# Re-slotting the step schedule: table transposes spread over the step, last table doubling split in two, accumulator start, upper parts and norm inverse moved

A Trainium2 kernel in raw Bass, reviewed for correctness before it was run.

## The reference

~~~python
import numpy as np
import jax
import jax.numpy as jnp
def _softmax(x, axis=-1):
    return jax.nn.softmax(x, axis=axis)
def _gelu(x):
    return jax.nn.gelu(x, approximate=True)
def _silu(x):
    return jax.nn.silu(x)
def _sigmoid(x):
    return jax.nn.sigmoid(x)
def _layernorm(x, axis=-1, eps=1e-05):
    m = jnp.mean(x, axis=axis, keepdims=True)
    v = jnp.var(x, axis=axis, keepdims=True)
    return (x - m) / jnp.sqrt(v + eps)
def _scatter_add(tgt, idx, src, axis=0):
    return tgt.at[idx].add(src)
def _segment_sum(src, seg, n):
    return jax.ops.segment_sum(src, seg, n)
kernel_name = 'mk_adj_resnorm_d1_adj_r2_c1aaba'
def setup_inputs(seed: int=0):
    np.random.seed(seed)
    _w = jnp.asarray
    def _rec_inputs():
        import jax
        import jax.numpy as jnp
        _gk = jax.random.key(seed)
        x = -0.003407 + 1.001 * jax.random.normal(jax.random.fold_in(_gk, 1), (32, 256, 64), jnp.float32)
        _a = jax.random.bernoulli(jax.random.fold_in(_gk, 2), 0.0625, (32, 256, 256))
        _a = jnp.logical_or(_a, jnp.swapaxes(_a, -1, -2))
        _a = jnp.logical_or(_a, jnp.eye(256, dtype=bool))
        _af = _a.astype(jnp.float32)
        adj = _af
        return (x, adj)
    x, adj = _rec_inputs()
    def _L0_gnn_setup():
        import jax, jax.numpy as jnp
        import numpy as np
        B, N, DIN, DOUT = (8, 128, 64, 64)
        AVG_D_LOG = 4.86
        EPS = 1e-05
        NEG_BIG = 1000000000.0
        N_AGG, N_SCALE = (4, 3)
        def _pna_forward(x, adj, W_pre, b_pre, W_post, b_post):
            n = adj.shape[1]
            h_i = jnp.broadcast_to(x[:, :, None, :], (x.shape[0], n, n, x.shape[-1]))
            h_j = jnp.broadcast_to(x[:, None, :, :], (x.shape[0], n, n, x.shape[-1]))
            h_cat = jnp.concatenate([h_i, h_j], axis=-1)
            h_mod = jnp.einsum('bnme,ed->bnmd', h_cat, W_pre) + b_pre
            deg = adj.sum(-1)
            deg_safe = jnp.maximum(deg, 1.0)[..., None]
            mask = (adj > 0)[..., None]
            s1 = jnp.einsum('bnm,bnmd->bnd', adj, h_mod)
            mean = s1 / deg_safe
            s2 = jnp.einsum('bnm,bnmd->bnd', adj, h_mod * h_mod)
            var = jax.nn.relu(s2 / deg_safe - mean * mean)
            std = jnp.sqrt(var + EPS)
            mx = jnp.max(jnp.where(mask, h_mod, -NEG_BIG), axis=2)
            mn = jnp.min(jnp.where(mask, h_mod, NEG_BIG), axis=2)
            m = jnp.concatenate([mean, mx, mn, std], axis=-1)
            log_deg = jnp.log(deg + 1.0)[..., None]
            amp = m * (log_deg / AVG_D_LOG)
            att = m * (AVG_D_LOG / jnp.maximum(log_deg, EPS))
            m_all = jnp.concatenate([m, amp, att], axis=-1)
            m_cat = jnp.concatenate([x, m_all], axis=-1)
            return jnp.einsum('bne,ed->bnd', m_cat, W_post) + b_post
        key = jax.random.key(seed)
        k1, k2, k3, k4, k5, k6 = jax.random.split(key, 6)
        inp = jax.random.normal(k1, (B, N, DIN), dtype=jnp.float32)
        adj = jax.random.randint(k2, (B, N, N), 0, 2).astype(jnp.float32)
        W_pre = jax.random.normal(k3, (2 * DIN, DIN), dtype=jnp.float32) / np.sqrt(2 * DIN)
        b_pre = jnp.zeros((DIN,), dtype=jnp.float32)
        post_in = (N_AGG * N_SCALE + 1) * DIN
        W_post = jax.random.normal(k4, (post_in, DOUT), dtype=jnp.float32) / np.sqrt(post_in)
        b_post = jnp.zeros((DOUT,), dtype=jnp.float32)
        return {'input': inp, 'adj': adj, 'W_pre': W_pre, 'b_pre': b_pre, 'W_post': W_post, 'b_post': b_post}
    _L0_gnn_all = _L0_gnn_setup()
    _L0_gnn_in = {k: v for k, v in _L0_gnn_all.items() if k in ('W_pre', 'b_pre', 'W_post', 'b_post')}
    del _L0_gnn_all
    return {'x': x, 'adj': adj, 'L0_gnn_W_pre': _L0_gnn_in['W_pre'], 'L0_gnn_b_pre': _L0_gnn_in['b_pre'], 'L0_gnn_W_post': _L0_gnn_in['W_post'], 'L0_gnn_b_post': _L0_gnn_in['b_post']}
def reference(x, adj, L0_gnn_W_pre, L0_gnn_b_pre, L0_gnn_W_post, L0_gnn_b_post):
    import jax
    import jax.numpy as jnp
    def _L0_gnn_ref(input, adj, W_pre, b_pre, W_post, b_post):
        import jax, jax.numpy as jnp
        import numpy as np
        B, N, DIN, DOUT = (8, 128, 64, 64)
        AVG_D_LOG = 4.86
        EPS = 1e-05
        NEG_BIG = 1000000000.0
        N_AGG, N_SCALE = (4, 3)
        def _pna_forward(x, adj, W_pre, b_pre, W_post, b_post):
            n = adj.shape[1]
            h_i = jnp.broadcast_to(x[:, :, None, :], (x.shape[0], n, n, x.shape[-1]))
            h_j = jnp.broadcast_to(x[:, None, :, :], (x.shape[0], n, n, x.shape[-1]))
            h_cat = jnp.concatenate([h_i, h_j], axis=-1)
            h_mod = jnp.einsum('bnme,ed->bnmd', h_cat, W_pre) + b_pre
            deg = adj.sum(-1)
            deg_safe = jnp.maximum(deg, 1.0)[..., None]
            mask = (adj > 0)[..., None]
            s1 = jnp.einsum('bnm,bnmd->bnd', adj, h_mod)
            mean = s1 / deg_safe
            s2 = jnp.einsum('bnm,bnmd->bnd', adj, h_mod * h_mod)
            var = jax.nn.relu(s2 / deg_safe - mean * mean)
            std = jnp.sqrt(var + EPS)
            mx = jnp.max(jnp.where(mask, h_mod, -NEG_BIG), axis=2)
            mn = jnp.min(jnp.where(mask, h_mod, NEG_BIG), axis=2)
            m = jnp.concatenate([mean, mx, mn, std], axis=-1)
            log_deg = jnp.log(deg + 1.0)[..., None]
            amp = m * (log_deg / AVG_D_LOG)
            att = m * (AVG_D_LOG / jnp.maximum(log_deg, EPS))
            m_all = jnp.concatenate([m, amp, att], axis=-1)
            m_cat = jnp.concatenate([x, m_all], axis=-1)
            return jnp.einsum('bne,ed->bnd', m_cat, W_post) + b_post
        return _pna_forward(input, adj, W_pre, b_pre, W_post, b_post)
    x = _layernorm(x + _L0_gnn_ref(x, adj, L0_gnn_W_pre, L0_gnn_b_pre, L0_gnn_W_post, L0_gnn_b_post), axis=-1)
    return x
_drawn_inputs = setup_inputs
def setup_inputs(seed=0):
    import zlib
    import numpy as np
    out = dict(_drawn_inputs(seed))
    spreads = {'L0_gnn_b_pre': (0.0, 0.1), 'L0_gnn_b_post': (0.0, 0.1)}
    factors = {}
    for name, (base, spread) in spreads.items():
        noise = np.random.default_rng([zlib.crc32(name.encode()), seed]).standard_normal(out[name].shape)
        drawn = base * np.exp(spread * noise) if base else spread * noise
        out[name] = jnp.asarray(drawn.astype(out[name].dtype))
    for name, factor in factors.items():
        out[name] = (out[name] * factor).astype(out[name].dtype)
    return out
~~~

## The kernel before

This version passed the check below.

~~~python
from contextlib import ExitStack
import numpy as np
import concourse.bass as bass
from concourse import mybir
F32 = mybir.dt.float32
F32R = mybir.dt.float32r
BF16 = mybir.dt.bfloat16
ALU = mybir.AluOpType
ACT = mybir.ActivationFunctionType
AX = mybir.AxisListType
P = 128
B, N, D = 32, 256, 64
H = N // P
K = 5
S = 2 ** K
ROWS = 2 * S
TILES = P // ROWS
GH = -(-P // K)
G = H * GH
R = G // TILES
PAD = GH * K
RH = R // H
FILLS = R // 2
TFILLS = -(-R // 4)
J = 3
AVG_D_LOG = 4.86
EPS = 1e-05
EMPTY = -1e9
CH = 4
CHUNKS = B // CH
T_SLOTS = (4, 6, 7, 8, 9, 10, 11)
HOT_SLOTS = (1, 1, 1, 0, 1, 1, 1, 1, 2, 1, 1, 1, 1)
STATS = 9
STORE_LAG = 6
DEG_SMALL = 4
LOOP_FIRST, UNROLL = 8, 4
LOOP_TRIPS = (B - LOOP_FIRST) // UNROLL
def constants():
    sign = np.zeros((P, RH, TILES, 2, S), np.float32)
    for g in range(GH):
        for i in range(min(K, P - K * g)):
            for s in range(S):
                sign[K * g + i, g // TILES, g % TILES, :, s] = 1.0 if s >> i & 1 else -1.0
    bias = np.array([[1.0 - bin(s % S).count("1")] for s in range(P)], np.float32)
    return np.eye(P, dtype=np.float32), sign.reshape(P, -1), bias
def pna_layer(nc, x, adj, w_pre, b_pre, w_post, b_post, ident_in, sign_in, bias_in, out):
    with ExitStack() as ctx:
        def sb(name, shape, dt=F32):
            return ctx.enter_context(nc.sbuf_tensor(name, shape, dt))
        def sem(name):
            return ctx.enter_context(nc.semaphore(name))
        ident = sb("ident", [P, P])
        sign_f = sb("sign_f", [P, RH, P])
        sign = sb("sign", [P, RH, P], BF16)
        hot_bias = sb("hot_bias", [P, 1])
        w_pq = sb("w_pq", [D + 1, 2 * D])
        w_qq = sb("w_qq", [D, 2 * D])
        w_pT = sb("w_pT", [D, D + 1])
        w_fold = sb("w_fold", [D, 2, J, D])
        w_sum = sb("w_sum", [D, J, D])
        w_x = sb("w_x", [D + 1, J, D])
        w_x0 = sb("w_x0", [D + 1, D])
        w_ms = sb("w_ms", [P, J, D])
        w_mx = sb("w_mx", [P, J, D])
        w_mean = sb("w_mean", [P, 3, J])
        adj_all = sb("adj_all", [P, 2, CH, H, N])
        deg = sb("deg", [P, B * H])
        deg1 = sb("deg1", [P, B * H])
        deg_safe = sb("deg_safe", [P, B * H])
        deg_inv = sb("deg_inv", [P, B * H])
        deg_part = sb("deg_part", [P, B * H])
        scaler = sb("scaler", [P, B * H, 2])
        x_in = [sb(f"x_in{i}", [P, H, D]) for i in range(2)]
        adj_in = [sb(f"adj_in{i}", [P, H, N]) for i in range(2)]
        adjT = [sb(f"adjT{i}", [P, H, N]) for i in range(2)]
        mask = [sb(f"mask{i}", [P, H, N], BF16) for i in range(2)]
        xT = [sb(f"xT{i}", [D + 1, H, PAD]) for i in range(4)]
        pq = [sb(f"pq{i}", [P, H, 3, D]) for i in range(2)]
        table = [sb(f"table{i}", [P, G, S]) for i in range(2)]
        parts = [sb(f"parts{i}", [P, G, 2, S]) for i in range(2)]
        tableT = [sb(f"tableT{i}", [P, R, P], F32R) for i in range(2)]
        hot = [sb(f"hot{i}", [P, R, N], F32R) for i in range(2)]
        acc = [sb(f"acc{i}", [P, 2, 2, N]) for i in range(2)]
        folded = sb("folded", [P, 2, N])
        best = [sb(f"best{i}", [P, N]) for i in range(2)]
        uv = [sb(f"uv{i}", [P, H, 2, D]) for i in range(2)]
        pool_a = sb("pool_a", [P, H, D])
        pool_b = sb("pool_b", [P, H, D])
        pool_c = sb("pool_c", [P, H, D])
        var = [sb(f"var{i}", [P, H, D]) for i in range(2)]
        ms = [sb(f"ms{i}", [P, H, 2, D]) for i in range(2)]
        msT = [sb(f"msT{i}", [P, H, P]) for i in range(4)]
        z = [sb(f"z{i}", [P, H, J, D]) for i in range(2)]
        zs = sb("zs", [P, H, 2, D])
        y1 = sb("y1", [P, H, D])
        y = [sb(f"y_out{i}", [P, H, D]) for i in range(2)]
        y_sq = sb("y_sq", [P, H, D])
        sumsq = sb("sumsq", [P, 2, H])
        root = sb("root", [P, 2, H])
        rstd = sb("rstd", [P, 2, H])
        result = [sb(f"result{i}", [P, H, D]) for i in range(2)]
        eps_col = sb("eps_col", [P, 1])
        ps_main = [ctx.enter_context(nc.psum_tensor(f"ps_main{i}", [P, 2, 2, N], F32)) for i in range(2)]
        ps_hot = [ctx.enter_context(nc.psum_tensor(f"ps_hot{i}", [P, 2, N], F32)) for i in range(2)]
        ps_fold = (ps_hot[0][0:D, 0, 0:D + 1], ps_hot[1][0:D + 1, 0, 0:J * D])
        ps_a = ctx.enter_context(nc.psum_tensor("ps_a", [P, 4 * P], F32))
        ps_b = ctx.enter_context(nc.psum_tensor("ps_b", [P, 4 * P], F32))
        s_const = sem("early_constants_loaded")
        s_const_late = sem("late_constants_loaded")
        s_x = [sem(f"x_loaded{i}") for i in range(2)]
        s_adj = [sem(f"adj_loaded{i}") for i in range(2)]
        s_all = [sem(f"adj_chunk_loaded{i}") for i in range(2)]
        s_out = [sem(f"stored{i}") for i in range(2)]
        s_fill = sem("fills_done")
        s_setup = sem("setup_step")
        s_setup_pe = sem("setup_pe")
        s_signs = sem("signs_ready")
        s_deg = sem("deg_step")
        s_log = sem("log_ready")
        s_adjT_ps = sem("adjT_in_psum")
        s_xT_ps = sem("xT_in_psum")
        s_q_ps = sem("q_in_psum")
        s_pq_ps = sem("pq_in_psum")
        s_tabT_ps = sem("tableT_in_psum")
        s_hot_ps = sem("hot_in_psum")
        s_sum_ps = sem("sums_in_psum")
        s_msT_ps = sem("msT_in_psum")
        s_z_ps = sem("z_in_psum")
        s_round = sem("round_in_psum")
        s_adjT = sem("adjT_ready")
        s_xT = sem("xT_ready")
        s_p = sem("p_ready")
        s_pq = sem("pq_ready")
        s_tabT = sem("tableT_ready")
        s_hot = sem("hot_ready")
        s_uv = sem("uv_ready")
        s_std = sem("std_ready")
        s_msT = sem("msT_ready")
        s_acc0 = sem("acc_started")
        s_z = sem("z_copied")
        s_sq = sem("sumsq_ready")
        s_root = sem("root_ready")
        s_tab = sem("table_step")
        s_upper = sem("upper_parts_ready")
        s_acc = sem("acc_step")
        s_fold = sem("fold_step")
        s_rstd = sem("rstd_ready")
        s_go_x = sem("go_x_transposes")
        s_go_mask = sem("go_mask")
        s_go_var = sem("go_var")
        s_mask = sem("mask_ready")
        s_lower = sem("lower_parts_ready")
        s_stat = sem("stats_step")
        s_y = sem("y_step")
        s_res = sem("result_ready")
        def wait(eng, s, value):
            if not isinstance(value, int) or value > 0:
                eng.wait_ge(s, value)
        def half(b, c):
            return 8 * b + (16 - 8 * (c % 2))
        def hot_fills(f):
            return range(sum(HOT_SLOTS[:f]), sum(HOT_SLOTS[:f + 1]))
        def at(s, n):
            return isinstance(s, int) and s == n
        def steps(eng, one_step):
            def has(s):
                return "".join(n for i, n in enumerate("PQMZ") if 0 <= s - i < B)
            for s in range(LOOP_FIRST):
                one_step(s, s % 4, has(s))
            with eng.Fori(0, LOOP_TRIPS) as i:
                for u in range(UNROLL):
                    one_step(UNROLL * i + (LOOP_FIRST + u), u, "PQMZ")
            for s in range(B, B + 3):
                one_step(s, s % 4, has(s))
        x_rows = x.rearrange("b (p t) d -> b p t d", t=H)
        adj_rows = adj.rearrange("b (p t) m -> b p t m", t=H)
        out_rows = out.rearrange("b (p t) d -> b p t d", t=H)
        post = w_post[D:, :].rearrange("(j k d) o -> k d j o", j=J, k=4)
        EARLY, LATE = 6, 9
        FILLED = 13
        SET_UP = 21
        DEG_FIRST = 1 + DEG_SMALL
        DEG_ALL = CHUNKS + 2 * DEG_SMALL
        block = ctx.enter_context(nc.Block())
        @block.sync
        def _(sp):
            def load(b, c):
                wait(sp, s_adjT_ps, b - 1)
                sp.dma_start(adj_in[c % 2][:], adj_rows[b]).then_inc(s_adj[c % 2], 16)
                wait(sp, s_xT_ps, b - 1)
                sp.dma_start(x_in[c % 2][:], x_rows[b]).then_inc(s_x[c % 2], 16)
            early = [
                (ident[:], ident_in),
                (w_qq[:, 0:D], w_pre[D:2 * D, :]), (w_pq[0:D, 0:D], w_pre[0:D, :]),
                (w_pq[0:D, D:2 * D], w_pre[D:2 * D, :]), (w_pq[D:D + 1, 0:D], b_pre.rearrange("(a d) -> a d", a=1)),
                (hot_bias[:], bias_in),
            ]
            late = [
                (sign_f[:].rearrange("p r c -> p (r c)"), sign_in),
                (w_x0[0:D, :], w_post[0:D, :]), (w_x0[D:D + 1, :], b_post.rearrange("(a d) -> a d", a=1)),
                (w_ms[0:D, :, :], post[0]), (w_ms[D:2 * D, :, :], post[3]),
                (w_mx[0:D, :, :], post[1]), (w_mx[D:2 * D, :, :], post[2]),
                (w_fold[:, 0, :, :], post[1]), (w_fold[:, 1, :, :], post[2]),
            ]
            assert (len(early), len(late)) == (EARLY, LATE)
            def load_chunk(c):
                if c >= 2:
                    sp.wait_ge(s_deg, 1 if c == 2 else 1 + DEG_SMALL + c - 2)
                sp.dma_start(adj_all[:, c % 2], adj_rows[CH * c:CH * c + CH].rearrange("b p t m -> p b t m")) \
                    .then_inc(s_all[c % 2], 16)
            sp.dma_start(*early[0]).then_inc(s_const, 16)
            load(0, 0)
            for dst, src in early[1:]:
                sp.dma_start(dst, src).then_inc(s_const, 16)
            sp.dma_start(*late[0]).then_inc(s_const_late, 16)
            load_chunk(0)
            load(1, 1)
            for dst, src in late[1:]:
                sp.dma_start(dst, src).then_inc(s_const_late, 16)
            for c in range(1, CHUNKS):
                load_chunk(c)
                if c in (3, 5):
                    load((c + 1) // 2, (c + 1) // 2)
            def store(b, c):
                wait(sp, s_res, b + 1)
                sp.dma_start(out_rows[b], result[c % 2][:]).then_inc(s_out[c % 2], 16)
            for b in range(UNROLL, 2 * UNROLL):
                load(b, b % 4)
                if b >= STORE_LAG:
                    store(b - STORE_LAG, (b - STORE_LAG) % 4)
            with sp.Fori(0, B // UNROLL - 2) as i:
                for u in range(UNROLL):
                    load(UNROLL * i + (2 * UNROLL + u), u)
                    store(UNROLL * i + (2 * UNROLL + u - STORE_LAG), (u - STORE_LAG) % 4)
            for b in range(B - STORE_LAG, B):
                store(b, b % 4)
            for c in range(2):
                sp.wait_ge(s_out[c], 16 * B // 2)
        @block.tensor
        def _(pe):
            def fold_p():
                pe.transpose(ps_fold[0], w_pq[:, 0:D], ident[0:D + 1, 0:D + 1]).then_inc(s_setup_pe, 1)
                pe.wait_ge(s_setup, 2)
                pe.matmul(ps_fold[1], w_pT[:], w_sum[:].rearrange("d j o -> d (j o)"), start=True, stop=True) \
                    .then_inc(s_setup_pe, 1)
            def adj_transposes(b, c):
                wait(pe, s_adj[c % 2], half(b, c))
                wait(pe, s_pq, b)
                wait(pe, s_tabT, TFILLS * (b - 1))
                for k in range(H):
                    for t in range(H):
                        last = pe.transpose(ps_a[:, (k * H + t) * P:(k * H + t + 1) * P],
                                            adj_in[c % 2][:, t, k::H], ident[:])
                last.then_inc(s_adjT_ps, 1)
            def x_transposes(b, c):
                wait(pe, s_x[c % 2], half(b, c))
                wait(pe, s_adjT, b + 1)
                pe.sem_inc(s_go_x, 1)
                for t in range(H):
                    last = pe.transpose(ps_a[0:D, t * P:(t + 1) * P], x_in[c % 2][:, t, :], ident[:])
                last.then_inc(s_xT_ps, 1)
            def q_rows(b, c):
                wait(pe, s_xT, b + 1)
                wait(pe, s_msT, b - 1)
                wait(pe, s_uv, b)
                wait(pe, s_z, b - 2)
                pe.matmul(ps_b[:, 0:H * PAD], w_qq[:], xT[c % 4][0:D].rearrange("d t m -> d (t m)"),
                          start=True, stop=True).then_inc(s_q_ps, 1)
            def pq_nodes(b, c):
                wait(pe, s_xT, b + 1)
                wait(pe, s_tabT, TFILLS * (b - 1) + 1)
                for t in range(H):
                    last = pe.matmul(ps_a[:, t * P:(t + 1) * P], xT[c % 4][:, t, 0:P], w_pq[:], start=True, stop=True)
                last.then_inc(s_pq_ps, 1)
            def hot_rows(b, c, f):
                wait(pe, s_hot, FILLS * b + f - 1)
                for r in range(2 * f, 2 * f + 2):
                    last = pe.matmul(ps_hot[(c + f) % 2][:, r % 2, :], sign[:, r % RH, :], mask[c % 2][:, r // RH, :],
                                     start=True, stop=True)
                last.then_inc(s_hot_ps, 1)
            def table_transposes(b, c, f, has):
                wait(pe, s_lower, H * b + (1 if 4 * (f + 1) <= RH else H))
                if "P" in has:
                    if f == 0:
                        wait(pe, s_xT, b + 2)
                    elif f == 1:
                        wait(pe, s_pq, b + 2)
                wait(pe, s_tabT, TFILLS * b + f)
                for r in range(4 * f, min(4 * f + 4, R)):
                    last = pe.transpose(ps_a[:, (r % 4) * P:(r % 4 + 1) * P],
                                        parts[c % 2][:, TILES * r:TILES * r + TILES].rearrange("p g a s -> p (g a s)"),
                                        ident[:])
                last.then_inc(s_tabT_ps, 1)
            def neighbour_sums(b, c):
                wait(pe, s_adjT, b + 1)
                wait(pe, s_pq, b + 1)
                wait(pe, s_msT, b)
                wait(pe, s_tab, K * (b + 1))
                for t in range(H):
                    for k in range(H):
                        last = pe.matmul(ps_b[:, t * P:(t + 1) * P], adjT[c % 2][:, k, t * P:(t + 1) * P],
                                         pq[c % 2][:, k, 1:3, :].rearrange("p a d -> p (a d)"),
                                         start=(k == 0), stop=(k == H - 1))
                last.then_inc(s_sum_ps, 1)
            def look_up(b, c, f):
                if f == 2:
                    wait(pe, s_acc0, b + 1)
                elif f > 2:
                    wait(pe, s_acc, (FILLS - 1) * b + f - 2)
                else:
                    wait(pe, s_acc, (FILLS - 1) * (b - 1) + FILLS - 2 + f)
                wait(pe, s_hot, FILLS * b + f + 1)
                if f % 2 == 0:
                    wait(pe, s_tabT, TFILLS * b + f // 2 + 1)
                for r in range(2 * f, 2 * f + 2):
                    for j in range(TILES):
                        rows = slice(ROWS * j, ROWS * (j + 1))
                        last = pe.matmul(ps_main[(c + f) % 2][:, j, r % 2, :], tableT[c % 2][rows, r, :],
                                         hot[c % 2][rows, r, :], start=True, stop=True)
                last.then_inc(s_round, 1)
            def ms_transposes(b, c, has):
                wait(pe, s_std, b + 1)
                if "P" in has:
                    wait(pe, s_tab, K * (b + 2))
                wait(pe, s_uv, b + 1)
                wait(pe, s_z, b - 1)
                for t in range(H):
                    last = pe.transpose(ps_b[:, t * P:(t + 1) * P], ms[c % 2][:, t].rearrange("p a d -> p (a d)"), ident[:])
                last.then_inc(s_msT_ps, 1)
            def z_nodes(b, c, t, has):
                if t == 0:
                    wait(pe, s_z, b)
                    wait(pe, s_msT, min(b + 2, B) if isinstance(b, int) else b + 2)
                    if "Q" in has:
                        wait(pe, s_uv, b + 3)
                    wait(pe, s_fold, 2 * (b + 1))
                zt = ps_b[:, t * J * D:(t + 1) * J * D]
                pe.matmul(zt, xT[c % 4][:, t, 0:P], w_x[:].rearrange("d j o -> d (j o)"), start=True, stop=False)
                pe.matmul(zt, msT[c % 4][:, t, :], w_ms[:].rearrange("d j o -> d (j o)"), start=False, stop=False)
                last = pe.matmul(zt, best[c % 2][:, t * P:(t + 1) * P], w_mx[:].rearrange("d j o -> d (j o)"),
                                 start=False, stop=True)
                if t == H - 1:
                    last.then_inc(s_z_ps, 1)
            def one_step(s, c, has):
                p, q, m, n = s, s - 1, s - 2, s - 3
                if at(s, 1):
                    pe.wait_ge(s_signs, 1)
                    pe.wait_ge(s_setup, 3)
                if at(s, 3):
                    pe.wait_ge(s_setup, SET_UP)
                for f in range(FILLS):
                    if "M" in has:
                        look_up(m, c - 2, f)
                    if "Q" in has and f in T_SLOTS:
                        table_transposes(q, c - 1, T_SLOTS.index(f), has)
                    if "Q" in has:
                        if f == 0:
                            wait(pe, s_mask, s)
                        if f == 1:
                            neighbour_sums(q, c - 1)
                        for i in hot_fills(f):
                            hot_rows(q, c - 1, i)
                    if "P" in has and f == 0:
                        adj_transposes(p, c)
                    if "Z" in has and f in (3, 4):
                        z_nodes(n, c - 3, f - 3, has)
                    if "P" in has and f == 2:
                        x_transposes(p, c)
                    if "P" in has and f == 5:
                        pq_nodes(p, c)
                        q_rows(p, c)
                    if "Q" in has and f == 12:
                        ms_transposes(q, c - 1, has)
                if at(s, 0):
                    fold_p()
            pe.wait_ge(s_const, 16 * EARLY)
            pe.wait_ge(s_fill, FILLED)
            steps(pe, one_step)
        @block.scalar
        def _(act):
            def adjT_copy(b, c):
                wait(act, s_adjT_ps, b + 1)
                wait(act, s_sum_ps, b - 1)
                wait(act, s_mask, b - 1)
                nc.scalar.activation(adjT[c % 2][:].rearrange("p k n -> p (k n)"), ps_a[:], ACT.Copy).then_inc(s_adjT, 1)
            def xT_copy(b, c):
                wait(act, s_xT_ps, b + 1)
                wait(act, s_z_ps, b - 3)
                nc.scalar.activation(xT[c % 4][0:D, :, 0:P], ps_a[0:D, 0:H * P].rearrange("p (t m) -> p t m", t=H),
                                     ACT.Copy).then_inc(s_xT, 1)
            def pq_copy(b, c):
                wait(act, s_pq_ps, b + 1)
                wait(act, s_sum_ps, b - 1)
                wait(act, s_stat, STATS * (b - 1))
                src = ps_a[:, 0:H * P].rearrange("p (t a d) -> p t a d", t=H, a=2)
                nc.scalar.activation(pq[c % 2][:, :, 0:2, :], src, ACT.Copy).then_inc(s_p, 1)
                nc.scalar.activation(pq[c % 2][:, :, 2, :], src[:, :, 1, :], ACT.Square).then_inc(s_pq, 1)
            def hot_copy(b, c, f):
                wait(act, s_hot_ps, FILLS * b + f + 1)
                if f == 0:
                    wait(act, s_round, FILLS * (b - 1))
                nc.scalar.activation(hot[c % 2][:, 2 * f:2 * f + 2, :], ps_hot[(c + f) % 2][:], ACT.Relu,
                                     bias=hot_bias[:, 0:1]).then_inc(s_hot, 1)
            def tableT_copy(b, c, f):
                wait(act, s_tabT_ps, TFILLS * b + f + 1)
                n = min(4, R - 4 * f)
                nc.scalar.activation(tableT[c % 2][:, 4 * f:4 * f + n, :],
                                     ps_a[:, 0:n * P].rearrange("p (r m) -> p r m", m=P), ACT.Copy).then_inc(s_tabT, 1)
            def uv_copy(b, c):
                wait(act, s_sum_ps, b + 1)
                wait(act, s_stat, STATS * (b - 1))
                for t in range(H):
                    last = nc.scalar.activation(uv[c % 2][:, t].rearrange("p a d -> p (a d)"), ps_b[:, t * P:(t + 1) * P],
                                                ACT.Copy, scale=deg_inv[:, bass.ds(H * b + t, 1)])
                last.then_inc(s_uv, 1)
            def std_root(b, c):
                wait(act, s_stat, STATS * (b + 1))
                nc.scalar.activation(ms[c % 2][:, :, 1, :], var[c % 2][:], ACT.Sqrt, bias=eps_col[:, 0:1]) \
                    .then_inc(s_std, 1)
            def msT_copy(b, c):
                wait(act, s_msT_ps, b + 1)
                wait(act, s_z_ps, b - 3)
                nc.scalar.activation(msT[c % 4][:].rearrange("p t n -> p (t n)"), ps_b[:, 0:H * P], ACT.Copy) \
                    .then_inc(s_msT, 1)
            def upper_parts(b, c, k):
                wait(act, s_tab, K * (b + 1))
                wait(act, s_tabT_ps, TFILLS * (b - 1))
                g = slice(GH * k, GH * (k + 1))
                nc.scalar.activation(parts[c % 2][:, g, 0, :].bitcast(F32R), table[c % 2][:, g, :], ACT.Copy) \
                    .then_inc(s_upper, 1)
            def start_acc(b, c):
                wait(act, s_round, FILLS * b + 1)
                wait(act, s_fold, 2 * (b - 1))
                nc.scalar.activation(acc[c % 2][:], ps_main[c % 2][:], ACT.Copy).then_inc(s_acc0, 1)
            def z_copy(b, c):
                wait(act, s_z_ps, b + 1)
                wait(act, s_y, 3 * (b - 1))
                nc.scalar.activation(z[c % 2][:].rearrange("p t j o -> p (t j o)"), ps_b[:, 0:H * J * D], ACT.Copy) \
                    .then_inc(s_z, 1)
            def square_sums(b, c):
                wait(act, s_y, 3 * (b + 1))
                wait(act, s_root, b - 1)
                for t in range(H):
                    nc.scalar.activation(y_sq[:, t, :], y[c % 2][:, t, :], ACT.Square, accum_out=sumsq[:, c % 2, t:t + 1]) \
                        .then_inc(s_sq, 1)
            def norm_root(b, c):
                wait(act, s_sq, H * (b + 1))
                wait(act, s_rstd, b - 1)
                nc.scalar.activation(root[:, c % 2, :], sumsq[:, c % 2, :], ACT.Sqrt, bias=eps_col[:, 0:1],
                                     scale=1.0 / D).then_inc(s_root, 1)
            def logs():
                wait(act, s_deg, DEG_ALL)
                nc.scalar.activation(scaler[:, :, 0], deg1[:], ACT.Ln).then_inc(s_log, 1)
            def one_step(s, c, has):
                p, q, m, n = s, s - 1, s - 2, s - 3
                if at(s, 1):
                    act.wait_ge(s_const_late, 16 * LATE)
                    nc.scalar.activation(sign[:], sign_f[:], ACT.Copy).then_inc(s_signs, 1)
                if at(s, 3):
                    logs()
                for f in range(FILLS):
                    if "M" in has and f == 0:
                        start_acc(m, c - 2)
                    if "P" in has and f == 0:
                        adjT_copy(p, c)
                    if "Q" in has and f == 0:
                        upper_parts(q, c - 1, 1)
                    if "Q" in has and f == 1:
                        uv_copy(q, c - 1)
                    if "Q" in has and f in T_SLOTS:
                        tableT_copy(q, c - 1, T_SLOTS.index(f))
                    if "Q" in has:
                        for i in hot_fills(f):
                            hot_copy(q, c - 1, i)
                    if "Z" in has and f == 4:
                        z_copy(n, c - 3)
                    if "P" in has and f == 2:
                        xT_copy(p, c)
                    if "P" in has and f == 5:
                        pq_copy(p, c)
                    if "Q" in has and f == 9:
                        std_root(q, c - 1)
                    if "Z" in has and f == 8:
                        square_sums(n, c - 3)
                    if "Z" in has and f == 9:
                        norm_root(n, c - 3)
                    if "Q" in has and f == 12:
                        msT_copy(q, c - 1)
                    if "P" in has and f == 11:
                        upper_parts(p, c, 0)
            act.wait_ge(s_const, 16 * EARLY)
            act.wait_ge(s_fill, FILLED)
            steps(act, one_step)
        @block.vector
        def _(dve):
            def table_step(b, c, i):
                if i == 0:
                    wait(dve, s_q_ps, b + 1)
                    wait(dve, s_lower, H * (b - 1))
                wait(dve, s_tab, K * b + i)
                low = table[c % 2][:, :, 0:1 << i]
                node = ps_b[:, 0:H * PAD].rearrange("p (g i) -> p g i", i=K)[:, :, i:i + 1].to_broadcast([P, G, 1 << i])
                nc.vector.tensor_tensor(table[c % 2][:, :, 1 << i:2 << i], low, node, ALU.max).then_inc(s_tab, 1)
            def take_round(b, c, r):
                wait(dve, s_round, FILLS * b + r + 1)
                if r == 1:
                    wait(dve, s_acc0, b + 1)
                else:
                    wait(dve, s_acc, (FILLS - 1) * b + r - 1)
                a = acc[c % 2][:]
                nc.vector.tensor_tensor(a, ps_main[(c + r) % 2][:], a, ALU.max).then_inc(s_acc, 1)
            def fold(b, c):
                wait(dve, s_acc, (FILLS - 1) * (b + 1))
                wait(dve, s_z_ps, b - 1)
                wait(dve, s_fold, 2 * b)
                a = acc[c % 2]
                nc.vector.tensor_tensor(folded[:], a[:, 0], a[:, 1], ALU.max).then_inc(s_fold, 1)
                wait(dve, s_fold, 2 * b + 1)
                nc.vector.tensor_tensor(best[c % 2][:], folded[:, 0, :], folded[:, 1, :], ALU.max).then_inc(s_fold, 1)
            def norm_inverse(b, c):
                wait(dve, s_root, b + 1)
                wait(dve, s_res, b - 1)
                nc.vector.reciprocal(rstd[:, c % 2, :], root[:, c % 2, :]).then_inc(s_rstd, 1)
            done = [0]
            def degree_chunk(c):
                wait(dve, s_all[c % 2], 16 * (c // 2 + 1))
                nc.vector.tensor_reduce(deg[:, H * CH * c:H * CH * (c + 1)], adj_all[:, c % 2].rearrange("p b t m -> p (b t) m"),
                                        AX.X, ALU.add).then_inc(s_deg, 1)
                done[0] += 1
            def degree_small(a, b):
                for out_, op in ((deg1, lambda: nc.vector.tensor_scalar(deg1[:, a:b], deg[:, a:b], 1.0, None, ALU.add)),
                                 (deg_safe, lambda: nc.vector.tensor_scalar(deg_safe[:, a:b], deg[:, a:b], 1.0, None, ALU.max)),
                                 (deg_inv, lambda: nc.vector.reciprocal(deg_inv[:, a:b], deg_safe[:, a:b])),
                                 (deg_part, lambda: nc.vector.tensor_tensor(deg_part[:, a:b], deg[:, a:b], deg_inv[:, a:b],
                                                                            ALU.mult))):
                    dve.wait_ge(s_deg, done[0])
                    op().then_inc(s_deg, 1)
                    done[0] += 1
            def inverse_logs():
                dve.wait_ge(s_log, 1)
                nc.vector.tensor_scalar(scaler[:, :, 1], scaler[:, :, 0], EPS, None, ALU.max).then_inc(s_log, 1)
                dve.wait_ge(s_log, 2)
                nc.vector.reciprocal(scaler[:, :, 1], scaler[:, :, 1]).then_inc(s_log, 1)
            setups = [0]
            def link(ins):
                setups[0] += 1
                ins.then_inc(s_setup, 1)
                dve.wait_ge(s_setup, setups[0])
            def setup_weights():
                dve.wait_ge(s_const_late, 16 * LATE)
                dve.wait_ge(s_setup_pe, 1)
                link(nc.vector.tensor_copy(w_pT[:], ps_fold[0]))
                link(nc.vector.tensor_tensor(w_sum[:], w_fold[:, 0], w_fold[:, 1], ALU.add))
                dve.wait_ge(s_setup_pe, 2)
                link(nc.vector.tensor_copy(w_x[:], ps_fold[1].rearrange("d (j o) -> d j o", j=J)))
            def finish_weights():
                link(nc.vector.tensor_tensor(w_x0[0:D, :], w_x0[0:D, :], ident[0:D, 0:D], ALU.add))
                link(nc.vector.tensor_tensor(w_x[:, 0, :], w_x[:, 0, :], w_x0[:], ALU.add))
                link(nc.vector.tensor_scalar(w_mx[D:2 * D], w_mx[D:2 * D], -1.0, None, ALU.mult))
                for i, w in enumerate((w_x, w_ms, w_mx)):
                    k = w.shape[0]
                    link(nc.vector.tensor_scalar(w[:, 1, :], w[:, 1, :], 1.0 / AVG_D_LOG, None, ALU.mult))
                    link(nc.vector.tensor_scalar(w[:, 2, :], w[:, 2, :], AVG_D_LOG, None, ALU.mult))
                    link(nc.vector.tensor_reduce(w_mean[0:k, i, :], w[:], AX.X, ALU.add))
                    link(nc.vector.tensor_scalar(w_mean[0:k, i, :], w_mean[0:k, i, :], 1.0 / D, None, ALU.mult))
                    link(nc.vector.tensor_tensor(w[:], w[:], w_mean[0:k, i, :].unsqueeze(2).to_broadcast([k, J, D]),
                                                 ALU.subtract))
            def one_step(s, c, has):
                p, q, m, n = s, s - 1, s - 2, s - 3
                if at(s, 0):
                    degree_chunk(0)
                    degree_small(0, H * CH)
                for r in range(FILLS):
                    if "M" in has and r:
                        take_round(m, c - 2, r)
                    if "P" in has and 6 <= r < 6 + K:
                        table_step(p, c, r - 6)
                    if "Z" in has and r == 10:
                        norm_inverse(n, c - 3)
                    if at(s, 2) and r in (2, 4, 6):
                        degree_chunk(4 + r // 2)
                        if r == 6:
                            degree_small(H * CH, H * B)
                    if at(s, 3) and r == 4:
                        inverse_logs()
                if at(s, 0):
                    setup_weights()
                    degree_chunk(1)
                if at(s, 1):
                    finish_weights()
                    for k in (2, 3, 4):
                        degree_chunk(k)
                if "M" in has:
                    fold(m, c - 2)
            dve.wait_ge(s_fill, FILLED)
            steps(dve, one_step)
        @block.gpsimd
        def _(pool):
            fills = [(w_pq[D:D + 1, D:2 * D], 0.0), (eps_col[:], EPS),
                     (table[0][:, :, 0:1], EMPTY), (table[1][:, :, 0:1], EMPTY)]
            for i in range(4):
                fills += [(xT[i][0:D, :, P:PAD], 0.0), (xT[i][D:D + 1], 1.0)]
            for i, (dst, value) in enumerate(fills):
                wait(pool, s_fill, i)
                nc.gpsimd.memset(dst, value).then_inc(s_fill, 1)
            pool.wait_ge(s_fill, len(fills))
            pool.wait_ge(s_const, 16 * EARLY)
            nc.gpsimd.tensor_scalar(w_qq[:, D:2 * D], w_qq[:, 0:D], -1.0, None, ALU.mult).then_inc(s_fill, 1)
            assert len(fills) + 1 == FILLED
            def neighbours(b, c):
                wait(pool, s_adjT, b + 1)
                wait(pool, s_hot_ps, FILLS * (b - 1))
                pool.sem_inc(s_go_mask, 1)
                nc.gpsimd.tensor_scalar(mask[c % 2][:], adjT[c % 2][:], 0.0, None, ALU.is_gt).then_inc(s_mask, 1)
            def statistics(b, c):
                wait(pool, s_uv, b + 1)
                wait(pool, s_msT_ps, b - 1)
                wait(pool, s_std, b - 1)
                u, v = uv[c % 2][:, :, 0, :], uv[c % 2][:, :, 1, :]
                p, mean = pq[c % 2][:, :, 0, :], ms[c % 2][:, :, 0, :]
                part = deg_part[:, bass.ds(H * b, H)].unsqueeze(2).to_broadcast([P, H, D])
                tensors = ((pool_a[:], p, part, ALU.mult), (mean, pool_a[:], u, ALU.add),
                           (pool_a[:], p, pool_a[:], ALU.subtract), (pool_b[:], mean, u, ALU.add),
                           (pool_b[:], pool_a[:], pool_b[:], ALU.mult), (pool_c[:], u, u, ALU.mult),
                           (pool_c[:], v, pool_c[:], ALU.subtract), (pool_c[:], pool_c[:], pool_b[:], ALU.add))
                for i, (dst, a, b_, op) in enumerate(tensors):
                    wait(pool, s_stat, STATS * b + i)
                    nc.gpsimd.tensor_tensor(dst, a, b_, op).then_inc(s_stat, 1)
                wait(pool, s_stat, STATS * b + len(tensors))
                pool.sem_inc(s_go_var, 1)
                nc.gpsimd.tensor_scalar(var[c % 2][:], pool_c[:], 0.0, None, ALU.max).then_inc(s_stat, 1)
            def lower_parts(b, c, k):
                wait(pool, s_upper, H * b + k + 1)
                wait(pool, s_tabT_ps, TFILLS * (b - 1))
                g = slice(GH * k, GH * (k + 1))
                nc.gpsimd.tensor_tensor(parts[c % 2][:, g, 1, :], table[c % 2][:, g, :], parts[c % 2][:, g, 0, :],
                                        ALU.subtract).then_inc(s_lower, 1)
            def scaled_sum(b, c):
                wait(pool, s_z, b + 1)
                wait(pool, s_y, 3 * b)
                scale = scaler[:, bass.ds(H * b, H), :].unsqueeze(3).to_broadcast([P, H, 2, D])
                nc.gpsimd.tensor_tensor(zs[:], z[c % 2][:, :, 1:3, :], scale, ALU.mult).then_inc(s_y, 1)
                wait(pool, s_y, 3 * b + 1)
                nc.gpsimd.tensor_tensor(y1[:], z[c % 2][:, :, 0, :], zs[:, :, 0, :], ALU.add).then_inc(s_y, 1)
                wait(pool, s_y, 3 * b + 2)
                wait(pool, s_res, b - 1)
                nc.gpsimd.tensor_tensor(y[c % 2][:], y1[:], zs[:, :, 1, :], ALU.add).then_inc(s_y, 1)
            def normalise(b, c):
                wait(pool, s_rstd, b + 1)
                wait(pool, s_out[c % 2], half(b, c) - 16)
                nc.gpsimd.tensor_tensor(result[c % 2][:], y[c % 2][:], rstd[:, c % 2, :].unsqueeze(2).to_broadcast([P, H, D]),
                                        ALU.mult).then_inc(s_res, 1)
            def one_step(s, c, has):
                if "Q" in has:
                    lower_parts(s - 1, c - 1, 1)
                    if at(s, 1):
                        pool.wait_ge(s_deg, DEG_FIRST)
                    if at(s, 5):
                        pool.wait_ge(s_deg, DEG_ALL)
                    statistics(s - 1, c - 1)
                if "P" in has:
                    neighbours(s, c)
                if "Z" in has:
                    if at(s, 3):
                        pool.wait_ge(s_log, 3)
                    scaled_sum(s - 3, c - 3)
                    normalise(s - 3, c - 3)
                if "P" in has:
                    lower_parts(s, c, 0)
            steps(pool, one_step)
_INS = ["x", "adj", "L0_gnn_W_pre", "L0_gnn_b_pre", "L0_gnn_W_post", "L0_gnn_b_post"]
def kernel(**inputs):
    import numpy as _np
    import concourse.bacc as _bacc
    from concourse import mybir as _mybir
    from concourse.bass_utils import run_bass_kernel_spmd as _run
    nc = _bacc.Bacc("TRN2", target_bir_lowering=False, num_devices=1)
    arrays, args = {}, []
    given = [(name, inputs[name]) for name in _INS] + list(zip(("ident", "sign", "bias"), constants()))
    for name, a in given:
        a = _np.ascontiguousarray(a)
        arrays[f"in_{name}_dram"] = a
        args.append(nc.dram_tensor(f"in_{name}_dram", a.shape, _mybir.dt.from_np(a.dtype), kind="ExternalInput").ap())
    args.append(nc.dram_tensor("out_0_dram", (B, N, D), F32, kind="ExternalOutput").ap())
    pna_layer(nc, *args)
    r = _run(nc, [arrays], core_ids=[0])
    return r.results[0]["out_0_dram"]
~~~

## The change

The change evens out the software pipeline of the PNA layer. Hot rows go one per slot, and the table transposes are spread from slot 1 to slot 12 between the other users of `ps_a`. The last doubling of the max table is done separately for each node half, so that the scalar engine can start `upper_parts` on the first half while the vector engine finishes the second. `start_acc` and the second `upper_parts` move to the end of the preceding step, and `norm_inverse` moves behind the rounds so that it no longer interrupts them.

~~~diff
--- before.py
+++ after.py
@@ -27,11 +27,13 @@
 EPS = 1e-05
 EMPTY = -1e9
 CH = 4
 CHUNKS = B // CH
-T_SLOTS = (4, 6, 7, 8, 9, 10, 11)
-HOT_SLOTS = (1, 1, 1, 0, 1, 1, 1, 1, 2, 1, 1, 1, 1)
+T_SLOTS = (1, 3, 4, 6, 8, 10, 12)
+HOT_SLOTS = (1,) * 13
+TAB = K - 1 + H
 STATS = 9
+TAB_SLOTS = (6, 7, 8, 9, 10, 11)
 STORE_LAG = 6
 DEG_SMALL = 4
 LOOP_FIRST, UNROLL = 8, 4
 LOOP_TRIPS = (B - LOOP_FIRST) // UNROLL
@@ -254,8 +256,9 @@
                 last.then_inc(s_adjT_ps, 1)
             def x_transposes(b, c):
                 wait(pe, s_x[c % 2], half(b, c))
                 wait(pe, s_adjT, b + 1)
+                wait(pe, s_tabT, TFILLS * (b - 1) + 1)
                 pe.sem_inc(s_go_x, 1)
                 for t in range(H):
                     last = pe.transpose(ps_a[0:D, t * P:(t + 1) * P], x_in[c % 2][:, t, :], ident[:])
                 last.then_inc(s_xT_ps, 1)
@@ -267,9 +270,9 @@
                 pe.matmul(ps_b[:, 0:H * PAD], w_qq[:], xT[c % 4][0:D].rearrange("d t m -> d (t m)"),
                           start=True, stop=True).then_inc(s_q_ps, 1)
             def pq_nodes(b, c):
                 wait(pe, s_xT, b + 1)
-                wait(pe, s_tabT, TFILLS * (b - 1) + 1)
+                wait(pe, s_tabT, TFILLS * (b - 1) + 3)
                 for t in range(H):
                     last = pe.matmul(ps_a[:, t * P:(t + 1) * P], xT[c % 4][:, t, 0:P], w_pq[:], start=True, stop=True)
                 last.then_inc(s_pq_ps, 1)
             def hot_rows(b, c, f):
@@ -281,10 +284,12 @@
             def table_transposes(b, c, f, has):
                 wait(pe, s_lower, H * b + (1 if 4 * (f + 1) <= RH else H))
                 if "P" in has:
                     if f == 0:
+                        wait(pe, s_adjT, b + 2)
+                    elif f == 1:
                         wait(pe, s_xT, b + 2)
-                    elif f == 1:
+                    elif f == 3:
                         wait(pe, s_pq, b + 2)
                 wait(pe, s_tabT, TFILLS * b + f)
                 for r in range(4 * f, min(4 * f + 4, R)):
                     last = pe.transpose(ps_a[:, (r % 4) * P:(r % 4 + 1) * P],
@@ -294,9 +299,9 @@
             def neighbour_sums(b, c):
                 wait(pe, s_adjT, b + 1)
                 wait(pe, s_pq, b + 1)
                 wait(pe, s_msT, b)
-                wait(pe, s_tab, K * (b + 1))
+                wait(pe, s_tab, TAB * (b + 1))
                 for t in range(H):
                     for k in range(H):
                         last = pe.matmul(ps_b[:, t * P:(t + 1) * P], adjT[c % 2][:, k, t * P:(t + 1) * P],
                                          pq[c % 2][:, k, 1:3, :].rearrange("p a d -> p (a d)"),
@@ -320,9 +325,9 @@
                 last.then_inc(s_round, 1)
             def ms_transposes(b, c, has):
                 wait(pe, s_std, b + 1)
                 if "P" in has:
-                    wait(pe, s_tab, K * (b + 2))
+                    wait(pe, s_tab, TAB * (b + 2))
                 wait(pe, s_uv, b + 1)
                 wait(pe, s_z, b - 1)
                 for t in range(H):
                     last = pe.transpose(ps_b[:, t * P:(t + 1) * P], ms[c % 2][:, t].rearrange("p a d -> p (a d)"), ident[:])
@@ -422,9 +427,9 @@
                 wait(act, s_z_ps, b - 3)
                 nc.scalar.activation(msT[c % 4][:].rearrange("p t n -> p (t n)"), ps_b[:, 0:H * P], ACT.Copy) \
                     .then_inc(s_msT, 1)
             def upper_parts(b, c, k):
-                wait(act, s_tab, K * (b + 1))
+                wait(act, s_tab, TAB * b + K + k)
                 wait(act, s_tabT_ps, TFILLS * (b - 1))
                 g = slice(GH * k, GH * (k + 1))
                 nc.scalar.activation(parts[c % 2][:, g, 0, :].bitcast(F32R), table[c % 2][:, g, :], ACT.Copy) \
                     .then_inc(s_upper, 1)
@@ -458,14 +463,10 @@
                     nc.scalar.activation(sign[:], sign_f[:], ACT.Copy).then_inc(s_signs, 1)
                 if at(s, 3):
                     logs()
                 for f in range(FILLS):
-                    if "M" in has and f == 0:
-                        start_acc(m, c - 2)
                     if "P" in has and f == 0:
                         adjT_copy(p, c)
-                    if "Q" in has and f == 0:
-                        upper_parts(q, c - 1, 1)
                     if "Q" in has and f == 1:
                         uv_copy(q, c - 1)
                     if "Q" in has and f in T_SLOTS:
                         tableT_copy(q, c - 1, T_SLOTS.index(f))
@@ -487,8 +488,12 @@
                     if "Q" in has and f == 12:
                         msT_copy(q, c - 1)
                     if "P" in has and f == 11:
                         upper_parts(p, c, 0)
+                    if "Q" in has and f == 12:
+                        start_acc(q, c - 1)
+                    if "P" in has and f == 12:
+                        upper_parts(p, c, 1)
             act.wait_ge(s_const, 16 * EARLY)
             act.wait_ge(s_fill, FILLED)
             steps(act, one_step)
         @block.vector
@@ -496,12 +501,15 @@
             def table_step(b, c, i):
                 if i == 0:
                     wait(dve, s_q_ps, b + 1)
                     wait(dve, s_lower, H * (b - 1))
-                wait(dve, s_tab, K * b + i)
-                low = table[c % 2][:, :, 0:1 << i]
-                node = ps_b[:, 0:H * PAD].rearrange("p (g i) -> p g i", i=K)[:, :, i:i + 1].to_broadcast([P, G, 1 << i])
-                nc.vector.tensor_tensor(table[c % 2][:, :, 1 << i:2 << i], low, node, ALU.max).then_inc(s_tab, 1)
+                if i < K:
+                    wait(dve, s_tab, TAB * b + i)
+                g = slice(0, G) if i < K - 1 else slice(GH * (i - K + 1), GH * (i - K + 2))
+                i = min(i, K - 1)
+                node = ps_b[:, 0:H * PAD].rearrange("p (g i) -> p g i", i=K)[:, g, i:i + 1].to_broadcast([P, g.stop - g.start, 1 << i])
+                nc.vector.tensor_tensor(table[c % 2][:, g, 1 << i:2 << i], table[c % 2][:, g, 0:1 << i], node, ALU.max) \
+                    .then_inc(s_tab, 1)
             def take_round(b, c, r):
                 wait(dve, s_round, FILLS * b + r + 1)
                 if r == 1:
                     wait(dve, s_acc0, b + 1)
@@ -572,12 +580,12 @@
                     degree_small(0, H * CH)
                 for r in range(FILLS):
                     if "M" in has and r:
                         take_round(m, c - 2, r)
-                    if "P" in has and 6 <= r < 6 + K:
-                        table_step(p, c, r - 6)
-                    if "Z" in has and r == 10:
-                        norm_inverse(n, c - 3)
+                    if "P" in has and r in TAB_SLOTS:
+                        table_step(p, c, TAB_SLOTS.index(r))
+                    if "M" in has and r == FILLS - 1:
+                        pass
                     if at(s, 2) and r in (2, 4, 6):
                         degree_chunk(4 + r // 2)
                         if r == 6:
                             degree_small(H * CH, H * B)
@@ -589,8 +597,10 @@
                 if at(s, 1):
                     finish_weights()
                     for k in (2, 3, 4):
                         degree_chunk(k)
+                if "Z" in has:
+                    norm_inverse(n, c - 3)
                 if "M" in has:
                     fold(m, c - 2)
             dve.wait_ge(s_fill, FILLED)
             steps(dve, one_step)
~~~

## The check

The check is the build for the chip, then a run in the instruction-level simulator with its race detector on. The run must end, and the outputs must be finite and agree with the reference within bounds. The ways it can end:

A. it passes
B. a data race: two accesses to the same memory (SBUF, PSUM or DRAM) that nothing orders, a PSUM bank conflict among them
C. a semaphore race: a wait that different increments can meet, or an increment or clear that is not ordered with a wait and can change what the wait sees
D. deadlock or hang: instructions wait on each other for ever, whether the build finds the cycle, the simulator stops, or the run times out
E. NaN or inf turns up in an output or on the way
F. wrong values: finite, but they differ from the reference by more than the check allows
G. a read of memory that was never written or still holds another tile's data, or an access out of bounds
H. the build refuses the kernel: no space, an operand or instruction that the hardware rules do not allow, or a check of the builder such as low-precision accumulation
I. the chip stops the program with an error

## The review, before the run

Constants: FILLS = 13, TFILLS = 7, GH = 26, G = 52, RH = 13, and TAB = 6. In step s the batches are p = s, q = s-1, m = s-2, n = s-3.

**`ps_a`, the place of least trust.** One bank now serves a new PE order: adj(p), T0(q), x(p), T1, T2, pq(p), T3 to T6. Each link is guarded.
- adj(p) waits `s_pq` ≥ p and `s_tabT` ≥ 7q, so T6 of q-1 has been copied.
- T0 waits `s_adjT` ≥ p+1.
- x(p) has the new `TFILLS * (b - 1) + 1` = 7q+1, which is T0's copy.
- T1 waits `s_xT` ≥ p+1, and T2 waits 7q+2.
- pq(p) waits 7q+3, which is T2's copy.
- T3 waits `s_pq` ≥ p+1, which follows both reads in `pq_copy`. T4 to T6 chain on `s_tabT`.
- At s = 0 the values are negative and skipped. At s = 32 there is no P work, and the chain on `s_tabT` suffices.

**`s_tab` counts.** Six DVE increments per batch come from `TAB_SLOTS` 6 to 11.
- Index 4 writes groups 0:26 and index 5 writes groups 26:52, because `g` is computed before `i = min(i, K - 1)`.
- Index 5 has no wait of its own. Index 4 already waited 6b+4 on the same engine, and the two halves are disjoint.
- `upper_parts` waits 6b+5 and 6b+6, the right halves.
- `neighbour_sums` waits 6(q+1) and `ms_transposes` waits 6(p+1), so `ps_b` is not overwritten while the table steps read it. No wait counted in `K` remains.

**Parts and table transposes.** T0 to T2 cover r < 12 and need only `lower_parts(q, 0)`. T3 starts at r = 12 and waits for both halves. The `upper_parts` order, and so the `s_upper` count, is unchanged. Reuse of `parts` waits `s_tabT_ps` ≥ 7(b-1).

**`start_acc` moved.**
- It runs as batch q at the end of step s and waits `s_round` 13q+1, which PE produces at slot 0 of step s+1.
- That `look_up(q, 0)` needs `s_acc` 12(q-1)+11 (DVE slot 11 of step s), `s_hot` 13q+1 and `s_tabT` 7q+1. None of these lies after `start_acc` on ACT.
- PE must first pass `ms_transposes(q)`, which needs `s_std` from ACT slot 9 and the table from DVE slot 11.
- The effective ACT order hardly changes: `start_acc` preceded `adjT_copy` before as well.
- FILLS is odd, so `ps_main[(c + f) % 2]` still alternates across batches. DVE's last round of m reads the other pair of banks. This matters because the Trainium skill's PSUM page counts two engines reading one bank as a collision.
- `acc` reuse waits `s_fold` 2(q-1), the fold of q-2.

**`norm_inverse` moved.**
- Pool's `normalise(n)`, and then `lower_parts(p, 0)`, now follow DVE's slot 12. That needs `look_up(m, 12)`, which depends on nothing later in Pool.
- T0(p) uses that result only at slot 1 of the next step.
- `s_root` and `s_rstd` still protect the two-deep `root` and `rstd`. `s_res` protects `rstd` reuse.

**Hot rows.** `HOT_SLOTS` sums to 13. `hot_rows(f)` waits for copy f-2, which ACT makes in slot f-2. `hot_copy(q, 0)` waits for all rounds of q-2 and precedes `tableT_copy(q, 0)`, so both `hot` and `tableT` reuse is covered.

**Start and end.**
- Step 1's x transposes now wait on T0(0). T0(0) needs step 0's lower part and `adjT` of batch 1, and SP's `load(3)` still gets through.
- `logs()` at step 3 waits for DVE step 2, which does not need it.
- At s = 32, `start_acc(31)` is served by PE's step 33, and all 32 batches are covered.

**Shapes.** The broadcast is [P, 26, 16] against 260 columns viewed as 52 by 5, which fits. Arithmetic and dtypes are unchanged.

**Remaining doubt.** A missed cross-engine cycle, or a limit on waits with loop-computed values. No new kind of wait is introduced.

A 90%, B 3%, C 1%, D 3%, E 0.5%, F 1%, G 0.5%, H 1%, I 0%.

Forecast: A

## The result

The version passed the check.

## An earlier try

An earlier version of this change failed with a data race:

~~~text
RaceCondition: Single-core race (core 0)
WRITE(acc0) without proper synchronization with prior op WRITE(acc0) which is Activation instruction #38, but this WRITE is only synchronized with Activation instructions through #31.
Prior Instruction I-3261 : ACT Activation wait:S[round_in_psum]>=1 out=[dt.float32@acc0_set:[[1024, 128], [1, 1024]]] in=[dt.float32@ps_main0_set:[[1024, 128], [1, 1024]], 0, 1, 0] func=ActivationFunctionType.Copy  update:S[acc_started]++1
Current Instruction I-3263 : ACT Activation wait:S[round_in_psum]>=1 out=[dt.float32@acc0_set:[[1024, 128], [1, 1024]]] in=[dt.float32@ps_main0_set:[[1024, 128], [1, 1024]], 0, 1, 0] func=ActivationFunctionType.Copy  update:S[acc_started]++1
~~~

From that version to this one:

~~~diff
--- before.py
+++ after.py
@@ -464,8 +464,6 @@
                 if at(s, 3):
                     logs()
                 for f in range(FILLS):
-                    if "M" in has and f == 0 and at(s, 2):
-                        start_acc(m, c - 2)
                     if "P" in has and f == 0:
                         adjT_copy(p, c)
                     if "Q" in has and f == 1:
@@ -491,10 +489,10 @@
                         msT_copy(q, c - 1)
                     if "P" in has and f == 11:
                         upper_parts(p, c, 0)
+                    if "Q" in has and f == 12:
+                        start_acc(q, c - 1)
                     if "P" in has and f == 12:
                         upper_parts(p, c, 1)
-                    if "Q" in has and f == 12:
-                        start_acc(q, c - 1)
             act.wait_ge(s_const, 16 * EARLY)
             act.wait_ge(s_fill, FILLED)
             steps(act, one_step)
~~~

## Which parts matter

Each of these was run through the same check:

- the change without its part at lines 271 to 286 (from `wait(pe, s_tabT, TFILLS * (b - 1) + 1)`) of the kernel before: deadlocked ("DeadlockException: Deadlock detected! / simulate(): machine quiescent with 33 timeline(s) still parked — deadlock: /   core 0 I-263: parked on DeviceAcquire { device: Engine { engine: PE, component: WAIT_STAGE }, role: OTHER, parts: DeviceParts { mask: 65535, mode: 0 } }")
- the change without its part at lines 298 to 324 (from `wait(pe, s_tab, K * (b + 1))`) of the kernel before: failed with a data race ("PsumBankConflict: PSUM bank conflict (core 0): PE WRITE(ps_b) and the earlier DVE READ(ps_b) both use PSUM bank 7, partitions 0-31, and nothing orders them: the earlier instruction is DVE instruction #21 and engine PE is only synchronized with DVE instructions through #19. Two engines may not access one 2048-byte PSUM bank within the same 32-partition quadrant at the same time, reads included and whether or not their bytes overlap (here partitions 0-127 on DVE and 0-127 on PE): the bank is one single-ported RAM per partition and the hardware does not arb")
- the change without its part at lines 491 to 503 (from `act.wait_ge(s_const, 16 * EARLY)`) of the kernel before: was refused by the build ("IndexError: slice (Some(5), Some(6), None) for dimension 2 is out of range [0, 5] for [128, 52, 5] /   line 599, in _: steps(dve, one_step) /   line 171, in steps: one_step(s, s % 4, has(s))")

## Why

The change makes three delicate moves, and runs decide part of each.

**One `start_acc` per batch.** ACT now calls `start_acc(q, c - 1)` once, at slot 12 of each step that has "Q", which is steps 1 to 32. The earlier try also kept `start_acc(m, c - 2)` at slot 0 of step 2. At step 1, q = 0, and at step 2, m = 0, so batch 0 was started twice. Both calls wait for `FILLS * b + 1` = 1 and both write `acc[0]`, which matches the two printed instructions. Nothing orders the second write after the first, so the detector stopped there. The extra increment would also have put `s_acc0` one too high for `wait(pe, s_acc0, b + 1)` in later batches; that was not run. The same edit swapped `start_acc` and `upper_parts(p, c, 1)`. No run isolates the swap, and the duplicate alone explains the message.

**The order of users of `ps_a`.** PE code order in a step is adjacency transposes (slot 0), table transposes T0 (1), x transposes (2), T1 (3), T2 (4), pq (5), T3 (6). The guards name the predecessor: T0 waits for `s_adjT`, T1 for `s_xT`, T3 for `s_pq`, and pq for `TFILLS * (b - 1) + 3`, which is T2's copy.

With the old guards left in place the run deadlocked. At step 1, T0 of batch 0 would wait in slot 1 for `wait(pe, s_xT, b + 2)`, the value 2. The second `xT_copy` needs the x transposes of batch 1, which stand in slot 2, later in the same PE queue. PE would wait for its own later instruction. The printed message names the PE wait stage but no semaphore, so the semaphore comes from the code.

The new line in `x_transposes`, `wait(pe, s_tabT, TFILLS * (b - 1) + 1)`, keeps PE off `ps_a` until T0's copy. `hot_rows` in slot 2 waits only for hot copy 0, which stands before that copy on ACT. Without the line PE could write while ACT reads; this was not run.

**Six table increments per batch.** The last doubling is issued twice, for groups 0 to 25 and 26 to 51, so `TAB = K - 1 + H` is 6. `neighbour_sums` and `ms_transposes` guard the reuse of `ps_b` with multiples of 6. Left at multiples of `K`, the run failed on a PE write of `ps_b` against a DVE read. Counted in code order, DVE instruction #21 is the sixth table step of batch 1, and #19 is the fourth, which brings `s_tab` to 10. The first PE write behind a wait for 10 is `ms_transposes` of batch 0, whose old wait is `K * (b + 2)`, so it is most likely the one caught. For `neighbour_sums` of batch 0 the old wait for 5 leaves out the sixth read, but `pe.wait_ge(s_setup, 3)` at step 1 already waits for a later DVE instruction.

`upper_parts` waits for `TAB * b + K + k`, so 6b + 5 for the first half and 6b + 6 for the second. The second half of the doubling has no wait of its own. The first half already waited for 6b + 4 on the same queue, and both read only columns finished by then.

With the part from line 491 left out, `table_step` met index 5 and the build refused the slice [5, 6) of 5. That shows the caller and the function belong together. The part appears to hold the two ACT insertions as well, so the refusal hides what their absence would do.

**Not settled by runs.** The move of `norm_inverse`, the even `HOT_SLOTS` and the new x-transpose wait were not left out singly. They rest on reading and on the pass itself.

## On a chip

No chip run is shown, so whether the new slots save time, and whether the fp32r look-ups give the same numbers on silicon, stays open; this rests on nothing shown. The simulator's bank-conflict report matters because the Trainium skill's PSUM page says the hardware does not stall on such an access but raises an error and may return wrong data.

## The review in hindsight

The forecast was right. The deciding step was writing out the PE order on `ps_a`, "adj(p), T0(q), x(p), T1, T2, pq(p), T3 to T6", and matching each link to the wait before it. The left-out run that deadlocked lies exactly there, so naming it the place of least trust was sound. "No wait counted in `K` remains" closed the data race that another left-out run showed.

One gap is real. On `start_acc` the review says "all 32 batches are covered", which shows at least one call per batch but not at most one. The earlier try failed on a second call for batch 0. The deleted lines at `f == 0` show that the old call is gone, and the review should have quoted them.

## What to carry to other kernels

When a call in a software pipeline moves to another step, list the batch it handles at the first two and last two steps, and check that each batch gets exactly one call; a leftover call for one step alone raced here.

When users of one PSUM bank are put in a new order, check each guard against the new predecessor. A guard that waits for a count which needs an instruction later in the same queue deadlocks.

When one instruction is split in two, recount every wait on its semaphore, including those that protect the buffer it reads.
